# A change to a kernel

A Trainium2 kernel in raw Bass. Each change is traced through the code before it is run; then its result is given, and at the end why.

## The inputs

From the reference program:

~~~python
kernel_name = 'mk_decoder_preln_d2_seqx_r4_52ee72'
~~~

The reference program's inputs, by name, type and shape:

~~~text
x: float32 [2, 512, 512]
ctx_2048: float32 [2, 1024, 512]
L0_attn_Wq: float32 [512, 512]
L0_attn_Wk: float32 [512, 512]
L0_attn_Wv: float32 [512, 512]
L0_attn_Wo: float32 [512, 512]
L0_xattn_wq: float32 [512, 512]
L0_xattn_bq: float32 [512]
L0_xattn_wkv: float32 [1024, 512]
L0_xattn_bkv: float32 [1024]
L0_xattn_wp: float32 [512, 512]
L0_xattn_bp: float32 [512]
L0_ffn_wg: float32 [8, 512]
L0_ffn_w1: float32 [8, 512, 704]
L0_ffn_w2: float32 [8, 352, 512]
L1_attn_w_project: float32 [1536, 512]
L1_attn_w_out: float32 [512, 512]
L1_xattn_q_w: float32 [512, 2048]
L1_xattn_q_b: float32 [2048]
L1_xattn_k_w: float32 [512, 2048]
L1_xattn_k_b: float32 [2048]
L1_xattn_v_w: float32 [512, 2048]
L1_xattn_v_b: float32 [2048]
L1_xattn_ki_w: float32 [512, 2048]
L1_xattn_ki_b: float32 [2048]
L1_xattn_vi_w: float32 [512, 2048]
L1_xattn_vi_b: float32 [2048]
L1_xattn_o_w: float32 [2048, 512]
L1_xattn_o_b: float32 [512]
L1_xattn_nq_s: float32 [2048]
L1_xattn_nkt_s: float32 [2048]
L1_xattn_nki_s: float32 [2048]
L1_ffn_sw1: float32 [2, 512, 352]
L1_ffn_sb1: float32 [2, 352]
L1_ffn_sw2: float32 [2, 352, 512]
L1_ffn_sb2: float32 [2, 512]
L1_ffn_rw1: float32 [32, 512, 352]
L1_ffn_rb1: float32 [32, 352]
L1_ffn_rw2: float32 [32, 352, 512]
L1_ffn_rb2: float32 [32, 512]
L1_ffn_router_w: float32 [512, 32]
L1_ffn_router_b: float32 [32]
~~~

## The kernel

This version passes the check below. Parts that the changes do not touch are left out, as marked.

~~~python
from contextlib import ExitStack
import numpy as np
import concourse.bass as bass
from concourse import mybir
P = 128
B, S, D = 2, 512, 512
T = B * S
NT = T // P
KC = D // P
H = 16
DH = D // H
HPC = P // DH
CTX = 1024
NE0, NE1, NSH = 8, 32, 2
TOP0, TOP1 = 2, 6
F = 352
FCH = [(0, 128), (128, 128), (256, 96)]
DX = 128
INNER = H * DX
NIMG = 257
LN_EPS = 1e-5
RMS_EPS = 1e-6
TOPK_EPS = 1e-20
MASKED = -1.0e30
ROUND = 12582912.0
# ... lines 26 to 31 stand in the diff
class Stage:
    def __init__(self, nc, name):
        self.nc, self.name, self.stack, self.sems = nc, name, ExitStack(), []
    def sbuf(self, name, shape, dt=F32):
        return self.stack.enter_context(self.nc.sbuf_tensor(f"{self.name}_{name}", shape, dt))
    def sem(self, name):
        s = self.nc.alloc_semaphore(f"{self.name}_{name}")
        self.sems.append(s)
        return s
    def __enter__(self):
        return self
    def __exit__(self, *exc):
        if exc[0] is None:
# ... lines 45 to 52 left out
        cast = st.sem("cast")
        with nc.Block() as block:
            @block.sync
            def _(sp):
                sp.dma_start(g.x[:, :, :], x.rearrange("(t p) d -> p t d", p=P)).then_inc(loaded, 16)
                sp.dma_start(g.ident[:, :], ident).then_inc(loaded, 16)
                sp.dma_start(g.ones[:, :], ones).then_inc(loaded, 16)
            @block.vector
            def _(dve):
                dve.wait_ge(loaded, 48)
                nc.vector.tensor_copy(g.ident16[:, :], g.ident[:, :]).then_inc(cast, 1)
                nc.vector.memset(g.ln_eps[:, :], LN_EPS).then_inc(cast, 1)
                nc.vector.memset(g.rms_eps[:, :], RMS_EPS).then_inc(cast, 1)
                dve.wait_ge(cast, 3)
def layer_norm(nc, g, name, turn=True, rows_dram=None):
    with Stage(nc, name) as st:
# ... lines 69 to 72 left out
        xn = st.sbuf("xn", [P, NT, D]) if turn else g.xt[:, :, :].rearrange("p k (a d) -> p (k a) d", d=D)
# ... lines 74 to 76 left out
        with nc.Block() as block:
            if rows_dram is not None:
                @block.sync
                def _(sp):
                    for half in range(2):
                        a, b = half * NT // 2, (half + 1) * NT // 2
                        sp.wait_ge(normed, b)
                        sp.dma_start(rows_dram[a * P:b * P, :].rearrange("(t p) d -> p t d", p=P),
                                     xn[:, a:b, :]).then_inc(rows_stored, 16)
                    sp.wait_ge(rows_stored, 32)
            @block.vector
            def _(dve):
# ... lines 89 to 96 left out
                for t in range(NT):
                    nc.vector.tensor_scalar(xn[:, t, :], g.x[:, t, :], mv[:, t, 0:1], rstd[:, t:t + 1],
                                            ALU.subtract, ALU.mult).then_inc(normed, 1)
            @block.scalar
            def _(act):
                act.wait_ge(mean_done, NT)
                nc.scalar.activation(std[:, :], mv[:, :, 1], ACT.Sqrt, bias=g.ln_eps[:, 0:1]).then_inc(std_done, 1)
                for t in range(NT if turn else 0):
                    act.wait_ge(turned, t + 1)
                    nc.scalar.activation(g.xt[:, :, t * P:(t + 1) * P],
                                         g.ps[:, t % 4, :].rearrange("p (k c) -> p k c", k=KC),
                                         ACT.Copy).then_inc(copied, 1)
            @block.tensor
            def _(pe):
                for t in range(NT if turn else 0):
                    pe.wait_ge(normed, t + 1)
                    if t >= 4:
                        pe.wait_ge(copied, t - 3)
                    for k in range(KC):
                        mm = nc.tensor.transpose(g.ps[:, t % 4, k * P:(k + 1) * P], xn[:, t, k * P:(k + 1) * P],
                                                 g.ident[:, :])
                    mm.then_inc(turned, 1)
def self_attention(nc, g, name, wqkv, wo, rope, mask):
    with Stage(nc, name) as st:
        qt = st.sbuf("qt", [P, B * KC, S])
        kt = st.sbuf("kt", [P, B * KC, S])
        v = st.sbuf("v", [P, B * KC, S // P, P])
        ot = st.sbuf("ot", [P, B * KC, S])
# ... lines 125 to 127 left out
        with Stage(nc, name + "_proj") as pr:
            project_self(nc, g, pr, wqkv, rope, qt, kt, v, wos, wo, wo_loaded, masks, mask)
        with Stage(nc, name + "_core") as co:
            attention_core(nc, g, co, qt, kt, v, ot, S // P, masks)
        with Stage(nc, name + "_out") as ou:
            made, added = ou.sem("made"), ou.sem("added")
            with nc.Block() as block:
                @block.tensor
                def _(pe):
                    pe.wait_ge(wo_loaded, 16)
                    for t in range(NT):
                        b, s = divmod(t * P, S)
                        if t >= 4:
                            pe.wait_ge(added, t - 3)
                        for k in range(KC):
                            mm = nc.tensor.matmul(g.ps[:, t % 4, :], ot[:, b * KC + k, s:s + P], wos[:, k, :],
                                                  start=(k == 0), stop=(k == KC - 1))
                        mm.then_inc(made, 1)
                @block.vector
                def _(dve):
                    for t in range(NT):
                        dve.wait_ge(made, t + 1)
                        nc.vector.tensor_tensor(g.x[:, t, :], g.x[:, t, :], g.ps[:, t % 4, :],
                                                ALU.add).then_inc(added, 1)
def project_self(nc, g, st, wqkv, rope, qt, kt, v, wos, wo, wo_loaded, masks, mask):
# ... lines 153 to 155 left out
    units = [(c, b, dst, part) for part, dst in enumerate((qt, kt)) for c in range(KC) for b in range(B)]
    RAW = 3
    if rope:
        cos, sin, swap = st.sbuf("cos", [P, S]), st.sbuf("sin", [P, S]), st.sbuf("swap", [P, P])
        raw, rc, rs = st.sbuf("raw", [P, RAW, S]), st.sbuf("rc", [P, 2, S]), st.sbuf("rs", [P, 2, S])
# ... lines 161 to 163 left out
    with nc.Block() as block:
        @block.sync
        def _(sp):
            for part in range(3):
                sp.dma_start(w[:, :, part * D:(part + 1) * D],
                             wqkv[:, part * D:(part + 1) * D].rearrange("(k p) n -> p k n", p=P)).then_inc(w_loaded, 16)
                if rope and part == 0:
                    sp.dma_start(cos[:, :], rope[0]).then_inc(r_loaded, 16)
                    sp.dma_start(sin[:, :], rope[1]).then_inc(r_loaded, 16)
                    sp.dma_start(swap[:, :], rope[2]).then_inc(r_loaded, 16)
            sp.dma_start(wos[:, :, :], wo.rearrange("(k p) n -> p k n", p=P)).then_inc(wo_loaded, 16)
            sp.dma_start(masks[:, :], mask).then_inc(wo_loaded, 16)
            sp.wait_ge(wo_loaded, 32)
        @block.tensor
        def _(pe):
# ... lines 179 to 186 left out
            for j, (c, b, dst, part) in enumerate(units):
# ... lines 188 to 191 left out
                for k in range(KC):
                    mm = nc.tensor.matmul(g.ps[:, j % 4, :], w[:, k, part * D + c * P:part * D + (c + 1) * P],
                                          g.xt[:, k, b * S:(b + 1) * S], start=(k == 0), stop=(k == KC - 1))
# ... lines 195 to 199 left out
            for t in range(NT):
                if t >= 2:
                    pe.wait_ge(v_copied, t - 1)
                for k in range(KC):
                    mm = nc.tensor.matmul(g.ps[:, 6 + t % 2, :], g.xt[:, k, t * P:(t + 1) * P], w[:, k, 2 * D:3 * D],
# ... lines 205 to 207 left out
        def _(act):
            for j, (c, b, dst, part) in enumerate(units):
# ... lines 210 to 213 left out
                out = raw[:, j % RAW, :] if rope else dst[:, b * KC + c, :]
                nc.scalar.activation(out, g.ps[:, j % 4, :], ACT.Copy,
                                     scale=DH ** -0.5 if part == 0 else 1.0).then_inc(copied, 1)
            for t in range(NT):
                b, kb = divmod(t, S // P)
                act.wait_ge(v_made, t + 1)
                nc.scalar.activation(v[:, b * KC:(b + 1) * KC, kb, :],
                                     g.ps[:, 6 + t % 2, :].rearrange("p (c d) -> p c d", c=KC),
                                     ACT.Copy).then_inc(v_copied, 1)
        if rope:
            @block.gpsimd
            def _(pool):
                pool.wait_ge(r_loaded, 48)
                for j in range(len(units)):
                    pool.wait_ge(copied, j + 1)
                    if j >= 2:
                        pool.wait_ge(rotated, j - 1)
                    nc.gpsimd.tensor_tensor(rc[:, j % 2, :], raw[:, j % RAW, :], cos[:, :],
                                            ALU.mult).then_inc(cos_done, 1)
            @block.vector
            def _(dve):
                dve.wait_ge(r_loaded, 48)
                for j, (c, b, dst, part) in enumerate(units):
                    dve.wait_ge(swapped, j + 1)
                    nc.vector.tensor_tensor(rs[:, j % 2, :], g.ps[:, 4 + j % 2, :], sin[:, :],
                                            ALU.mult).then_inc(sin_done, 1)
                    dve.wait_ge(sin_done, j + 1)
                    dve.wait_ge(cos_done, j + 1)
                    nc.vector.tensor_tensor(dst[:, b * KC + c, :], rc[:, j % 2, :], rs[:, j % 2, :],
                                            ALU.add).then_inc(rotated, 1)
def attention_core(nc, g, st, qt, kt, v, ot, nkt, masks=None):
    causal = masks is not None
    NI, U, QB = B * KC, HPC * (S // P), S // P
    NK = nkt * P
    SB = 4 if causal else 2
    sbank = (lambda k: k % SB) if causal else (lambda k: 2 * (k % SB))
# ... lines 250 to 258 stand in the diff
    max_done = st.sem("max_done")
    exp_done = st.sem("exp_done")
    rinv_done = st.sem("rinv_done")
    prob_done = st.sem("prob_done")
    turned = [st.sem(f"turned{n}") for n in range(HALVES)]
# ... lines 264 to 271 stand in the diff
        return g.ps[:, sbank(k):sbank(k) + (1 if causal else 2), :].rearrange("p a n -> p (a n)")[:, 0:n]
# ... lines 273 to 278 stand in the diff
                u = U * i + k
# ... lines 280 to 292 stand in the diff
                                              stop=True)
                    mm.then_inc(scores, 1)
                kk = k - SKEW
                if first and kk < 0:
                    return
                w = u - SKEW
                if not tail or kk < U:
                    wq = kk % QB
                    pe.wait_ge(prob_done, w + 1)
                    for half in range(HALVES):
                        if causal:
                            if not (first and kk < 2):
                                pe.wait_ge(pt_done[0], w - 1)
# ... lines 306 to 310 left out
                        for n, j in enumerate(tiles):
                            mm = nc.tensor.transpose(g.ps[:, t_bank(kk, half), n * P:(n + 1) * P],
                                                     prob[:, kk % PR, j * P:(j + 1) * P], g.ident[:, :])
                        mm.then_inc(turned[half], 1)
                if kk % QB == 0 and not (first and kk == 0):
                    hh = (kk // QB - 1) % HPC
                    heads = HPC * i + kk // QB
# ... lines 318 to 321 left out
                        pe.wait_ge(ot_done, i)
                    for j in range(nkt):
                        a = j * P if causal else 0
                        mm = nc.tensor.matmul(g.ps[hh * DH:(hh + 1) * DH, 6, a:S], vm[:, j, hh * DH:(hh + 1) * DH],
                                              pt[:, hh % 2, j, a:S], start=(j == 0), stop=(j == nkt - 1))
                    mm.then_inc(pv_done, 1)
            for k in range(U):
                step(0, k, first=True)
            with pe.Fori(1, NI) as i:
                for k in range(U):
                    step(i, k)
            for k in range(U, U + SKEW + 1):
# ... lines 334 to 340 stand in the diff
                    nc.vector.tensor_reduce(nmax[:, k % PR:k % PR + 1], s_ps(k, width(k % QB)), X_AXIS, ALU.max,
                                            negate=True).then_inc(max_done, 1)
                if not (first and k < 1) and k <= U:
                    dve.wait_ge(exp_done, u)
                    s = (k - 1) % PR
                    nc.vector.reciprocal(rinv[:, s:s + 1], rsum[:, s:s + 1]).then_inc(rinv_done, 1)
                kk = k - SKEW
                if (first and kk < 0) or kk >= U:
# ... lines 349 to 354 stand in the diff
                n = wq + 1 if causal else 4
# ... lines 356 to 366 stand in the diff
        def _(act):
# ... lines 368 to 376 stand in the diff
                            act.wait_ge(turned[half], u - PR + 1)
                    s = k % PR
# ... lines 379 to 384 stand in the diff
                    hh, wq = divmod(kk % U, QB)
                    act.wait_ge(turned[1], w + 1)
                    if wq == 0 and not (first and hh < 2):
                        act.wait_ge(pv_done, HPC * i + kk // QB - 1)
                    nc.scalar.activation(pt[:, hh % 2, 4:8, wq * P:(wq + 1) * P],
                                         g.ps[:, t_bank(kk, 1), :].rearrange("p (j q) -> p j q", j=4),
# ... lines 391 to 409 stand in the diff
                u = U * i + k
                h, qb = divmod(k, QB)
                n = width(qb)
                pool.wait_ge(rinv_done, u + 1)
# ... lines 414 to 433 stand in the diff
                step(0, k, first=True)
            with pool.Fori(1, NI - 1) as i:
                for k in range(U):
                    step(i, k)
            for k in range(U):
                step(NI - 1, k, last=True)
def cross_attention0(nc, g, name, ctxt, wq, bq_cols, wkvt, bk_cols, bkv, wp, bp):
    xn = g.xt[:, :, :].rearrange("p k (a d) -> p (k a) d", d=D)
    NKT = CTX // P
    with Stage(nc, name) as st:
        qt = st.sbuf("qt", [P, B * KC, S])
        kt = st.sbuf("kt", [P, B * KC, CTX])
# ... lines 446 to 448 left out
        with Stage(nc, name + "_proj") as pr:
            project_cross0(nc, g, pr, xn, ctxt, wq, bq_cols, wkvt, bk_cols, bkv, wp, qt, kt, v, wpt, wp_scale)
        ot = st.sbuf("ot", [P, B * KC, S])
        with Stage(nc, name + "_core") as co:
            attention_core(nc, g, co, qt, kt, v, ot, NKT)
        with Stage(nc, name + "_out") as ou:
            output_cross0(nc, g, ou, ot, wpt, wp_scale, bp)
def project_cross0(nc, g, st, xn, ctxt, wq, bq_cols, wkvt, bk_cols, bkv, wp, qt, kt, v, wpt, wp_scale):
    NKT = CTX // P
    NCH = B * CTX // 512
    RING = 2
# ... lines 460 to 492 left out
    with nc.Block() as block:
        @block.sync
        def _(sp):
            sp.dma_start(wkv[:, :, 0:D], wkvt[:, 0:D].rearrange("(k p) n -> p k n", p=P)).then_inc(wkv_loaded, 16)
            for n in range(NCH):
# ... lines 498 to 503 left out
                if n == 0:
# ... lines 505 to 509 left out
                    for n, src in enumerate((wq, wp)):
                        sp.dma_start(w_rows[n][:, :, :], src.rearrange("(c p) n -> p c n", p=P)).then_inc(w_loaded[n], 16)
        @block.vector
        def _(dve):
# ... lines 514 to 540 left out
            nc.vector.tensor_scalar(bqss[:, :], bqs[:, :], DH ** -0.5, None, ALU.mult).then_inc(bias_done, 1)
# ... lines 542 to 559 left out
            for j in range(2 * KC):
# ... lines 561 to 564 left out
                nc.vector.scalar_tensor_tensor(qs[:, j % 2, :], g.ps[:, j % 4, :], wq_scale[:, c:c + 1],
                                               xs_row[:, b * S:(b + 1) * S], ALU.mult, ALU.mult).then_inc(q_scaled, 1)
        @block.scalar
        def _(act):
            def keys(n):
                b, half = divmod(n, CTX // 512)
                for c in range(KC):
                    m = KC * n + c
                    act.wait_ge(k_made, m + 1)
                    nc.scalar.activation(kt[:, b * KC + c, half * 512:(half + 1) * 512], g.ps[:, m % 4, :], ACT.Identity,
                                         bias=bks[:, c:c + 1]).then_inc(k_done, 1)
            def whole(first, n):
                for j in range(first, first + n):
                    act.wait_ge(clipped, j + 1)
                    nc.scalar.activation(jobs[j][1], rounded[:, j % 2, :], ACT.Copy, bias=-ROUND).then_inc(ints, 1)
            def turn(n, dst):
                act.wait_ge(turned, n + 1)
                nc.scalar.activation(dst, g.ps[:, 6 + n % 2, 0:256].bitcast(BF16).rearrange("p (k c) -> p k c", k=KC),
                                     ACT.Copy).then_inc(turned_done, 1)
# ... lines 584 to 591 left out
            for n, c in enumerate(range(KC)):
# ... lines 593 to 597 left out
            for n in range(2):
                act.wait_ge(row_made, 4 * (n + 1))
                nc.scalar.activation(xs_row[:, n * 512:(n + 1) * 512], g.ps[:, 4 + n, :], ACT.Copy).then_inc(row_done, 1)
            act.wait_ge(bias_done, 1)
            for j in range(2 * KC):
                c, b = divmod(j, B)
                act.wait_ge(q_scaled, j + 1)
                nc.scalar.activation(qt[:, b * KC + c, :], qs[:, j % 2, :], ACT.Identity, bias=bqss[:, c:c + 1],
                                     scale=DH ** -0.5).then_inc(q_done, 1)
        @block.tensor
        def _(pe):
# ... lines 609 to 627 left out
            for n, (_, whole, _) in enumerate(jobs):
# ... lines 629 to 643 left out
            for j in range(2 * KC):
# ... lines 645 to 647 left out
                for k in range(KC):
                    mm = nc.tensor.matmul(g.ps[:, j % 4, :], wqt[:, k, c * P:(c + 1) * P],
                                          xqt[:, k, b * S:(b + 1) * S], start=(k == 0), stop=(k == KC - 1))
                mm.then_inc(q_made, 1)
def output_cross0(nc, g, st, ot, wpt, wp_scale, bp):
# ... lines 653 to 660 left out
    rows, tops, scaled, inverted = st.sem("rows"), st.sem("tops"), st.sem("scaled"), st.sem("inverted")
# ... lines 662 to 665 left out
    with nc.Block() as block:
        @block.sync
        def _(sp):
            sp.dma_start(bps[:, :], bp.partition_broadcast(P)).then_inc(b_loaded, 16)
        @block.gpsimd
        def _(pool):
            pool.wait_ge(b_loaded, 16)
            for t in range(NT):
                nc.gpsimd.tensor_tensor(g.x[:, t, :], g.x[:, t, :], bps[:, :], ALU.add).then_inc(biased, 1)
# ... lines 675 to 683 left out
        def _(pe):
# ... lines 685 to 689 left out
            for t in range(NT):
                b, s = divmod(t * P, S)
                for k in range(KC):
                    mm = nc.tensor.transpose(g.ps[:, t, k * P:(k + 1) * P], ot[:, b * KC + k, s:s + P], g.ident[:, :])
                mm.then_inc(rows, 1)
# ... lines 695 to 708 left out
        def _(dve):
# ... lines 710 to 712 left out
            for t in range(NT):
                dve.wait_ge(rows, t + 1)
# ... lines 715 to 736 left out
        def put(act, t):
            act.wait_ge(turned, t + 1)
            nc.scalar.activation(oqt[:, t, :, :],
                                 g.ps[:, t % 2, 0:256].bitcast(BF16).rearrange("p (k c) -> p k c", k=KC),
                                 ACT.Copy).then_inc(turned_done, 1)
        @block.scalar
        def _(act):
            act.wait_ge(row_made, 1)
            nc.scalar.activation(ws_row[:, :], g.ps[:, 7, :], ACT.Copy).then_inc(row_done, 1)
            for t in range(NT):
                act.wait_ge(clipped, t + 1)
                nc.scalar.activation(o_int[:, t, :], rounded[:, t, :], ACT.Copy, bias=-ROUND).then_inc(ints, 1)
                if t >= 1:
                    put(act, t - 1)
            put(act, NT - 1)
def router(nc, g, st, name, wr, bias, experts, top_k, gates, iota_e, pick, best):
# ... lines 753 to 761 left out
    loaded, made, exped, step = st.sem("loaded"), st.sem("made"), st.sem("exped"), st.sem("step")
    shape = [P, NT, experts]
    def over(a):
        return a.rearrange("p (t o) -> p t o", o=1).to_broadcast(shape)
    with nc.Block() as block:
        @block.sync
        def _(sp):
            sp.dma_start(w[:, :, :], wr.rearrange("(k p) e -> p k e", p=P)).then_inc(loaded, 16)
            sp.dma_start(iota[:, :], iota_e[0:experts].partition_broadcast(P)).then_inc(loaded, 16)
            if bias is not None:
                sp.dma_start(bs[:, :], bias.partition_broadcast(P)).then_inc(loaded, 16)
        @block.tensor
        def _(pe):
            pe.wait_ge(loaded, 32 if bias is None else 48)
            for t in range(NT):
                for k in range(KC):
                    mm = nc.tensor.matmul(g.ps[:, 0, t * experts:(t + 1) * experts], g.xt[:, k, t * P:(t + 1) * P],
                                          w[:, k, :], start=(k == 0), stop=(k == KC - 1))
            mm.then_inc(made, 1)
        @block.scalar
        def _(act):
            act.wait_ge(step, 3)
            nc.scalar.activation(logit[:, :, :], logit[:, :, :], ACT.Exp).then_inc(exped, 1)
        @block.vector
        def _(dve):
# ... lines 787 to 800 left out
            then(nc.vector.tensor_tensor(logit[:, :, :], logit[:, :, :], over(top[:, :]), ALU.subtract))
# ... lines 802 to 821 left out
def experts_all_tokens(nc, g, st, w1, w2, experts, gates, gated, b1_rows=None, b2_rows=None, pool_work=None):
# ... lines 823 to 845 left out
    with nc.Block() as block:
        @block.sync
        def _(sp):
# ... lines 849 to 862 left out
            if experts > 2:
                with sp.Fori(1, experts // 2) as i:
# ... lines 865 to 868 left out
            def _(pool):
                pool_work(pool)
        @block.tensor
        def _(pe):
            def expert(i, slot, first=False):
                e = 2 * i + slot
                pe.wait_ge(w1_loaded[slot], 16 * i + 16)
                for u in range(HU):
# ... lines 877 to 881 left out
                    for part in range(2 if gated else 1):
                        for k in range(KC):
                            mm = nc.tensor.matmul(g.ps[0:fn, bank(u, part), :],
                                                  w1s[slot][:, k, part * F + f0:part * F + f0 + fn],
                                                  g.xt[:, k, half * 512:(half + 1) * 512], start=(k == 0),
# ... lines 887 to 889 left out
                for t in range(NT):
# ... lines 891 to 894 left out
                    for f, (f0, fn) in enumerate(FCH):
# ... lines 896 to 898 left out
            if not gated:
                pe.wait_ge(b_loaded, 32)
                for f, (f0, fn) in enumerate(FCH):
# ... lines 902 to 916 left out
            if experts > 2:
                with pe.Fori(1, experts // 2) as i:
# ... lines 919 to 921 left out
        def _(act):
            if not gated:
                act.wait_ge(b_turned, 1)
                for f, (f0, fn) in enumerate(FCH):
                    if f != 1:
                        a, n = (0, 2) if f == 0 else (2, 1)
                        nc.scalar.activation(b1t[0:fn, a:a + n, :],
                                             g.ps[0:fn, 0, a * experts:(a + n) * experts].rearrange(
                                                 "p (f e) -> p f e", f=n), ACT.Copy).then_inc(b_done, 1)
                nc.scalar.activation(gt[:, :], g.ps[0:experts, 1:3, :].rearrange("p a n -> p (a n)"),
                                     ACT.Copy).then_inc(b_done, 1)
            def expert(i, slot, first=False):
                e = 2 * i + slot
                if not gated:
                    for rows, lo, hi in ((P, 0, NF - 1), (FCH[-1][1], NF - 1, NF)):
                        nc.scalar.activation(b1[0:rows, slot, lo:hi],
                                             b1t[0:rows, lo:hi, bass.ds(e, 1)].rearrange("p f o -> p (f o)"),
                                             ACT.Copy).then_inc(b1_put, 1)
# ... lines 940 to 957 left out
            if experts > 2:
                with act.Fori(1, experts // 2) as i:
# ... lines 960 to 962 left out
        def _(dve):
# ... lines 964 to 988 left out
            if experts > 2:
                with dve.Fori(1, experts // 2) as i:
# ... lines 991 to 995 left out
def place_tokens(nc, g, st, a, experts, top_k, pick, places, block_row, blocks, zeros_stored, table):
# ... lines 997 to 1011 left out
    loaded, step, ranked, zeroed = st.sem("loaded"), st.sem("step"), st.sem("ranked"), st.sem("zeroed")
    with nc.Block() as block:
        @block.sync
        def _(sp):
            sp.dma_start(earlier[:, :], a["earlier"]).then_inc(loaded, 16)
            sp.dma_start(iota[:, :], a["iota"].partition_broadcast(P)).then_inc(loaded, 16)
            sp.wait_ge(zeroed, 1)
            sp.dma_start(table.rearrange("(p n) o -> p (n o)", p=P), zeros[:, :]).then_inc(zeros_stored, 16)
        @block.gpsimd
        def _(pool):
            nc.gpsimd.memset(zeros[:, :], 0.0).then_inc(zeroed, 1)
# ... lines 1023 to 1036 left out
        def _(dve):
# ... lines 1038 to 1060 left out
            then(nc.vector.tensor_tensor(begin[:, :], end[:, :], need[:, :], ALU.subtract))
# ... lines 1062 to 1080 left out
def place_tokens_back(nc, g, st, table, blocks, scattered, top_k, index):
    rows = st.sbuf("rows", [blocks, P])
    loaded, turned, done = st.sem("loaded"), st.sem("turned"), st.sem("done")
    with nc.Block() as block:
        @block.sync
        def _(sp):
            sp.wait_ge(scattered, 16 * top_k * NT)
            sp.dma_start(rows[:, :], table.rearrange("(n p) o -> n (p o)", p=P)).then_inc(loaded, 16)
        @block.tensor
        def _(pe):
            pe.wait_ge(loaded, 16)
            nc.tensor.transpose(g.ps[:, 0, 0:blocks], rows[:, :], g.ident[0:blocks, 0:blocks]).then_inc(turned, 1)
        @block.vector
        def _(dve):
            dve.wait_ge(turned, 1)
            nc.vector.tensor_copy(index[:, :], g.ps[:, 0, 0:blocks]).then_inc(done, 1)
            dve.wait_ge(done, 1)
def experts_by_block(nc, g, st, w1, w2, b1_cols, gated, blocks, block_row, index, rows_dram, y_dram):
# ... lines 1099 to 1126 left out
    def rings(eng, step, before=None, after=None):
        for s in range(R):
            step(0, s, first=True)
        with eng.Fori(1, NR - 1) as i:
            for s in range(R):
                step(i, s)
        for s in range(R):
            step(NR - 1, s, last=(s == R - 1))
    with nc.Block() as block:
        @block.sync
        def _(sp):
            def step(i, s, first=False, last=False):
                j = R * i + s
                if not first:
                    sp.wait_ge(y_made, j - R + 1)
                e = sp.value_load(block_row[0:1, bass.ds(j, 1)], min_val=0, max_val=w1.shape[0] - 1)
                sp.dma_start(w1s[s][:, :, :], w1[e, :, :].rearrange("(k p) f -> p k f", p=P)).then_inc(w_loaded[s], 16)
                sp.dma_start(w2s[s][:, 0:2, :], w2[e, 0:256, :].rearrange("(c p) n -> p c n", p=P)).then_inc(w_loaded[s], 16)
                sp.dma_start(w2s[s][0:FCH[2][1], 2, :], w2[e, 256:F, :]).then_inc(w_loaded[s], 16)
                if not gated:
                    sp.dma_start(b1s[:, s, :], b1_cols[e, :, :]).then_inc(w_loaded[s], 16)
            rings(sp, step)
        @block.gpsimd
        def _(pool):
            def put(i, s):
                nc.gpsimd.tensor_copy(idx[:, s:s + 1], index[:, bass.ds(R * i + s, 1)]).then_inc(idx_put, 1)
            def step(i, s, first=False, last=False):
                j = R * i + s
                if not first or s == R - 1:
                    pool.wait_ge(x_turned, j - R + 2)
                pool.wait_ge(idx_put, j + 1)
                if s < R - 1:
                    put(i, s + 1)
                elif not last:
                    put(i + 1, 0)
                nc.gpsimd.indirect_dma_start(xg[:, s, :], None, rows_dram[:, :],
                                             bass.IndirectOffsetOnAxis(ap=idx[:, s:s + 1], axis=0)).then_inc(xg_loaded[s], 16)
# ... lines 1164 to 1166 left out
        def _(pe):
# ... lines 1168 to 1175 left out
            def outputs(i, s, free):
# ... lines 1177 to 1180 left out
                for f, (f0, fn) in enumerate(FCH):
# ... lines 1182 to 1184 left out
            def step(i, s, first=False, last=False):
                j = R * i + s
                if not last:
# ... lines 1188 to 1195 left out
                for half in range(2 if gated else 1):
                    for f, (f0, fn) in enumerate(FCH):
# ... lines 1198 to 1210 left out
        def _(act):
            def rows(i, s, free):
# ... lines 1213 to 1216 left out
                nc.scalar.activation(xgt[:, s % 2, :, :], g.ps[:, s % 2, :].rearrange("p (k c) -> p k c", k=KC),
                                     ACT.Copy).then_inc(xt_done, 1)
# ... lines 1219 to 1222 left out
            def step(i, s, first=False, last=False):
                j = R * i + s
                if not last:
                    if s < R - 1:
                        rows(i, s + 1, not (first and s < 1))
                    else:
                        rows(i + 1, 0, True)
                act.wait_ge(h_made, j + 1)
                free = not (first and s < 2)
                if gated:
                    if free:
                        act.wait_ge(h_done, HD * j - HD)
                    for rws, lo, hi in FULL:
                        nc.scalar.activation(silu[0:rws, s % 2, lo:hi, :],
                                             g.ps[0:rws, 2 + s % 2, lo * P:hi * P].rearrange("p (f c) -> p f c", f=hi - lo),
                                             ACT.Silu).then_inc(silu_done, 1)
                else:
# ... lines 1240 to 1242 left out
                    for f, (f0, fn) in enumerate(FCH):
# ... lines 1244 to 1249 left out
            rows(0, 0, False)
# ... lines 1251 to 1256 left out
        def _(dve):
# ... lines 1258 to 1263 left out
            def step(i, s, first=False, last=False):
                j = R * i + s
                if gated:
                    for n, (rws, lo, hi) in enumerate(FULL):
# ... lines 1268 to 1271 left out
                        nc.vector.tensor_tensor(ht[0:rws, s % 2, lo:hi, :],
                                                g.ps[0:rws, 4 + s % 2, lo * P:hi * P].rearrange("p (f c) -> p f c", f=hi - lo),
                                                silu[0:rws, s % 2, lo:hi, :], ALU.mult).then_inc(h_done, 1)
# ... lines 1275 to 1280 left out
def combine(nc, g, st, top_k, places, best, y_dram):
    RING = 8
    rows = st.sbuf("rows", [P, RING, D])
    loaded = [st.sem(f"loaded{n}") for n in range(RING)]
    added = st.sem("added")
    with nc.Block() as block:
        @block.gpsimd
        def _(pool):
            for n in range(top_k * NT):
                if n >= RING:
                    pool.wait_ge(added, n - RING + 1)
                nc.gpsimd.indirect_dma_start(rows[:, n % RING, :], None, y_dram[:, :],
                                             bass.IndirectOffsetOnAxis(ap=places[:, n:n + 1], axis=0)
                                             ).then_inc(loaded[n % RING], 16)
        @block.vector
        def _(dve):
            for n in range(top_k * NT):
                k, t = divmod(n, NT)
                dve.wait_ge(loaded[n % RING], 16 * (n // RING + 1))
                if k:
                    dve.wait_ge(added, n - NT + 1)
                nc.vector.scalar_tensor_tensor(g.x[:, t, :], rows[:, n % RING, :], best[:, t, k:k + 1], g.x[:, t, :],
                                               ALU.mult, ALU.add).then_inc(added, 1)
# ... lines 1304 to 1333 left out
                def _(sp):
                    sp.dma_start(ids[:, :], a["ids"]).then_inc(ids_loaded, 16)
                    sp.wait_ge(ids_loaded, 16)
                @block.vector
                def _(dve):
                    nc.vector.memset(even[:, :, :], 1.0 / NSH).then_inc(set_, 1)
                    dve.wait_ge(set_, 1)
# ... lines 1341 to 1351 left out
                def _(pool):
                    scatter(pool)
# ... lines 1354 to 1359 left out
def second_biases(nc, g, st, experts, gates, b2_rows):
# ... lines 1361 to 1364 left out
    with nc.Block() as block:
        @block.sync
        def _(sp):
            sp.dma_start(b2[:, :], b2_rows).then_inc(loaded, 16)
        @block.tensor
        def _(pe):
            for t in range(NT):
                mm = nc.tensor.transpose(g.ps[0:experts, t // 4, t % 4 * P:(t % 4 + 1) * P], gates[:, t, :], g.ident[:, :])
            mm.then_inc(turned, 1)
            pe.wait_ge(loaded, 16)
            pe.wait_ge(done, 1)
            for t in range(NT):
                if t >= 4:
                    pe.wait_ge(added, t - 3)
                nc.tensor.matmul(g.ps[:, 4 + t % 4, :], gt[:, t * P:(t + 1) * P], b2[:, :], start=True,
                                 stop=True).then_inc(made, 1)
        @block.scalar
        def _(act):
            act.wait_ge(turned, 1)
            nc.scalar.activation(gt[:, :], g.ps[0:experts, 0:2, :].rearrange("p a n -> p (a n)"),
                                 ACT.Copy).then_inc(done, 1)
        @block.vector
        def _(dve):
            for t in range(NT):
                dve.wait_ge(made, t + 1)
                nc.vector.tensor_tensor(g.x[:, t, :], g.x[:, t, :], g.ps[:, 4 + t % 4, :], ALU.add).then_inc(added, 1)
def cross_attention1(nc, g, name, a):
    NKT = CTX // P
    k_dram = nc.dram_tensor("k_raw", (B * H, P, CTX), F32, kind="Internal").ap()
    q_dram = nc.dram_tensor("q_raw", (B * H, P, S), F32, kind="Internal").ap()
# ... lines 1395 to 1416 left out
                def _(pool):
                    pool.wait_ge(o_loaded, 32)
                    for t in range(NT):
                        nc.gpsimd.tensor_tensor(g.x[:, t, :], g.x[:, t, :], bo[:, :], ALU.add).then_inc(biased, 1)
                @block.tensor
                def _(pe):
                    pe.wait_ge(o_loaded, 32)
                    for t in range(NT):
                        b, s = divmod(t * P, S)
                        if t >= 4:
                            pe.wait_ge(added, t - 3)
                        for h in range(H):
                            mm = nc.tensor.matmul(g.ps[:, t % 4, :], ot[:, b * H + h, s:s + P], wo[:, h, :],
                                                  start=(h == 0), stop=(h == H - 1))
                        mm.then_inc(made, 1)
                @block.vector
                def _(dve):
                    for t in range(NT):
                        dve.wait_ge(made, t + 1)
                        dve.wait_ge(biased, t + 1)
                        nc.vector.tensor_tensor(g.x[:, t, :], g.x[:, t, :], g.ps[:, t % 4, :],
                                                ALU.add).then_inc(added, 1)
def project_kq1(nc, g, st, a, ctx, ctx_loaded, k_dram, q_dram, rk, rq, k_scale):
# ... lines 1440 to 1454 left out
    squared, summed, zeroed = st.sem("squared"), st.sem("summed"), st.sem("zeroed")
    stored = [st.sem(f"stored{n}") for n in range(UH)]
    total, rooted, inverted, scaled = st.sem("total"), st.sem("rooted"), st.sem("inverted"), st.sem("scaled")
    with nc.Block() as block:
        @block.sync
        def _(sp):
            def load(h, slot, first=False):
                if not first:
                    sp.wait_ge(made, UH * (h - 1))
                for n, src in enumerate((ki_w, k_w, q_w)):
                    sp.dma_start(w[slot][:, n, :, :],
                                 src[:, bass.ds(h * DX, DX)].rearrange("(k p) n -> p k n", p=P)).then_inc(w_loaded[slot], 16)
            def store(h):
                for u in range(UH):
                    sp.wait_ge(done, UH * h + u + 1)
                    if u < 4:
                        b, half = divmod(u, 2)
                        dst = k_dram[h + b * H, :, half * 512:(half + 1) * 512]
                    else:
                        dst = q_dram[h + (u - 4) * H, :, :]
                    sp.dma_start(dst, raw[:, u, :]).then_inc(stored[u], 16)
# ... lines 1476 to 1531 left out
        def _(act):
            def head(i, slot, first=False):
                h = 2 * i + slot
                nc.scalar.activation(bias[:, slot, :], cols[:, :, bass.ds(h, 1)].rearrange("p n o -> p (n o)"),
                                     ACT.Copy).then_inc(bias_put, 1)
# ... lines 1537 to 1553 left out
            act.wait_ge(zeroed, 2)
# ... lines 1555 to 1563 left out
        def _(dve):
# ... lines 1565 to 1571 left out
            nc.vector.memset(eps_q[:, :], RMS_EPS * DX).then_inc(zeroed, 1)
# ... lines 1573 to 1582 left out
            for c in range(NS // 512):
                dve.wait_ge(rooted, c + 1)
                dst = rk[:, c * 512:(c + 1) * 512] if c < B * 2 else rq[:, (c - B * 2) * 512:(c - B * 2 + 1) * 512]
                nc.vector.reciprocal(dst, rms[:, c % 2, :]).then_inc(inverted, 1)
        @block.gpsimd
        def _(pool):
# ... lines 1589 to 1596 left out
            nc.gpsimd.memset(sums[:, :], 0.0).then_inc(zeroed, 1)
            pool.wait_ge(zeroed, 2)
# ... lines 1599 to 1603 left out
def project_v1(nc, g, st, a, ctx, v_dram):
    NKT = CTX // P
# ... lines 1606 to 1609 left out
    RING = 4
    w = [st.sbuf(f"w{n}", [P, 2, KC, 512]) for n in range(2)]
    bias = st.sbuf("bias", [P, 2, INNER])
    rows = st.sbuf("rows", [P, RING, 512])
# ... lines 1614 to 1617 left out
    with nc.Block() as block:
        @block.sync
        def _(sp):
            def load(n, slot, first=False):
                if not first:
                    sp.wait_ge(made, UT * (n - 1))
                for m, src in enumerate((a["L1_xattn_vi_w"], a["L1_xattn_v_w"])):
                    sp.dma_start(w[slot][:, m, :, :],
                                 src[:, bass.ds(n * 512, 512)].rearrange("(k p) n -> p k n", p=P)).then_inc(w_loaded[slot], 16)
            def store(n):
                for t in range(UT):
                    b, kb = divmod(t, NKT)
                    sp.wait_ge(done, UT * n + t + 1)
                    sp.dma_start(v_dram[bass.ds(n * HG + b * H, HG), kb, :, :].rearrange("h p d -> p h d"),
                                 rows[:, t % RING, :].rearrange("p (h d) -> p h d", h=HG)).then_inc(stored[t % RING], 16)
# ... lines 1633 to 1693 left out
def attention_core1(nc, g, st, a, k_dram, q_dram, v_dram, rk, rq, k_scale, ot, wo, bo, o_loaded):
    NKT, QB = CTX // P, S // P
    HP, U = 2, 2 * QB
    NI = B * H // HP
    NB = NI // B
    SB, SKEW, PR = 2, 2, 4
# ... lines 1700 to 1703 left out
    prob = g.xt
# ... lines 1705 to 1709 left out
    scores = st.sem("scores")
# ... lines 1711 to 1713 left out
    prob_done = st.sem("prob_done")
# ... lines 1715 to 1718 left out
    def s_ps(n):
        return g.ps[:, 2 * (n % SB):2 * (n % SB) + 2, :].rearrange("p a n -> p (a n)")
# ... lines 1721 to 1733 left out
    with nc.Block() as block:
        @block.sync
        def _(sp):
            def load(i, s, first=False):
                j = HP * i + s
                if not first:
                    sp.wait_ge(scores, QB * (j - 1))
# ... lines 1741 to 1754 left out
        def _(pe):
            def step(i, n, b=0, nb=0, first=False, tail=False):
                u = U * i + n
                s, qb = divmod(n % U, QB)
                if not tail:
# ... lines 1760 to 1767 left out
                    mm.then_inc(scores, 1)
# ... lines 1769 to 1772 left out
                if nn < U:
                    pe.wait_ge(prob_done, w + 1)
# ... lines 1775 to 1782 left out
                if nn % QB == 0 and not (first and nn == 0):
# ... lines 1784 to 1787 left out
                    pe.wait_ge(v_loaded[hs], 16 * (i + (nn // QB + 1) // HP))
# ... lines 1789 to 1798 left out
        def _(dve):
# ... lines 1800 to 1805 left out
            def step(i, n, b=0, nb=0, first=False, tail=False):
                u = U * i + n
                s, qb = divmod(n % U, QB)
                if not tail:
                    dve.wait_ge(scores, u + 1)
# ... lines 1811 to 1814 left out
                if not (first and n < 1) and n <= U:
                    dve.wait_ge(exp_done, u)
                    nc.vector.reciprocal(rinv[:, (n - 1) % PR, :], rsum[:, (n - 1) % PR, :]).then_inc(rinv_done, 1)
                nn = n - SKEW
                if not (first and nn < 0) and nn < U:
# ... lines 1820 to 1822 left out
                    if wq == 0 and not (first and nn // QB < HP):
                        dve.wait_ge(pv_done, HP * i + nn // QB - 1)
# ... lines 1825 to 1837 left out
        def _(act):
            def store(j, s):
                act.wait_ge(pv_done, j + 1)
                nc.scalar.activation(ot[:, j, :], g.ps[:, 6 + s, :], ACT.Copy).then_inc(ot_done, 1)
            def step(i, n, b=0, nb=0, first=False, tail=False):
                u = U * i + n
                if not tail:
                    act.wait_ge(max_done, u + 1)
                    if not (first and n < PR):
                        for half in range(2):
                            act.wait_ge(turned[half], u - PR + 1)
# ... lines 1849 to 1853 left out
                if not (first and nn < 0) and nn < U:
# ... lines 1855 to 1857 left out
                    if wq == 0 and not (first and nn // QB < HP):
                        act.wait_ge(pv_done, HP * i + nn // QB - 1)
                    nc.scalar.activation(pt[:, hs, 4:8, wq * P:(wq + 1) * P],
                                         g.ps[:, 5, :].rearrange("p (m q) -> p m q", m=4), ACT.Copy).then_inc(pt_done[1], 1)
# ... lines 1862 to 1872 left out
        def _(pool):
            def put_q(j, s, b, loads):
                pool.wait_ge(kq_loaded[s], 32 * loads)
                nc.gpsimd.tensor_tensor(q[:, s, :], q[:, s, :], rq[:, b * S:(b + 1) * S], ALU.mult).then_inc(q_done, 1)
            def step(i, n, b=0, nb=0, first=False):
                u = U * i + n
                s, qb = divmod(n, QB)
# ... lines 1880 to 1883 left out
                ins.then_inc(prob_done, 1)
# ... lines 1885 to 1897 left out
            def _(sp):
                sp.dma_start(out.rearrange("(t p) d -> p t d", p=P), g.x[:, :, :]).then_inc(stored, 16)
                sp.wait_ge(stored, 16)
# ... lines 1901 to 1903 left out
        def sb(name, shape, dt=F32):
            return stack.enter_context(nc.sbuf_tensor(name, shape, dt))
        g.x = sb("residual", [P, NT, D])
        g.xt = sb("normed", [P, KC, T])
# ... lines 1908 to 1985 left out
~~~

## The check

Each version is built for the chip and then run in the instruction-level simulator with its race detector on. The run must end, and the outputs must be finite and agree with the reference within bounds. A version can fail by a data race, a semaphore race, a deadlock, NaN or inf, wrong values, a read of memory that it has not written, or a refusal by the build. The simulator fills memory that was never written with NaN and refuses most reads of bytes that still belong to an earlier tile. The race detector takes semaphore waits and drains, with what follows from them, as order. Queue order serves between TensorE's matmuls and transposes, except in the row-tile case below; on another engine it does not order a compute instruction's write after an earlier compute instruction's read, whatever the distance. It also counts as data races, when nothing orders them, two engines on one PSUM bank and 32-partition quadrant, reads included; two matmuls from different row tiles of one tiling mode into one bank and quadrant; and two Pool instructions in which different Q7 cores both read or both write the same 16 partitions, the cores being counted from each operand's start partition. A wait on an engine's compute instruction covers its earlier compute instructions. Most reads of SBUF or PSUM bytes last written under another tensor's name are refused, padding included.

## Change 1, to the kernel above

~~~diff
--- before.py
+++ after.py
@@ -26,6 +26,7 @@
 ALU = mybir.AluOpType
 ACT = mybir.ActivationFunctionType
 F32 = mybir.dt.float32
+F32R = mybir.dt.float32r
 BF16 = mybir.dt.bfloat16
 U32 = mybir.dt.uint32
 X_AXIS = mybir.AxisListType.X
@@ -250,9 +251,16 @@
     SKEW = 3 if causal else 2
     PR = 4
     HALVES = 1 if causal else 2
-    qm = st.sbuf("qm", [P, HPC, S])
+    SPLIT = U - 6
+    QK = [("q", qt, S), ("k", kt, NK)]
+    high = [st.sbuf(f"{c}_high", [P, n], F32R) for c, _, n in QK]
+    low = [st.sbuf(f"{c}_low", [P, n], F32R) for c, _, n in QK]
+    packed = [st.sbuf(f"{c}_packed", [P, HPC, n], F32R) for c, _, n in QK]
+    q_packed, k_packed = packed
+    ROWS = [(high[0], low[0], high[0], low[0]), (high[1], high[1], low[1], low[1])]
+    PACK = 16 * sum(len(r) for r in ROWS)
     vm = st.sbuf("vm", [P, nkt, P])
-    prob = st.sbuf("prob", [P, PR, NK])
+    prob = g.xt
     pt = st.sbuf("pt", [P, 2, nkt, S])
     nmax, rsum, rinv = st.sbuf("nmax", [P, PR]), st.sbuf("rsum", [P, PR]), st.sbuf("rinv", [P, PR])
     scores = st.sem("scores")
@@ -264,8 +272,9 @@
     pt_done = [st.sem(f"pt_done{n}") for n in range(HALVES)]
     pv_done = st.sem("pv_done")
     ot_done = st.sem("ot_done")
-    zeroed = st.sem("zeroed")
-    qm_done = st.sem("qm_done")
+    high_done = st.sem("high_done")
+    low_done = st.sem("low_done")
+    packed_in = [st.sem(f"packed_in{h}") for h in range(HPC)]
     vm_done = st.sem("vm_done")
     width = (lambda qb: (qb + 1) * P) if causal else (lambda qb: NK)
     def s_ps(k, n):
@@ -273,6 +282,20 @@
     def t_bank(k, half):
         return 4 + k % 2 if causal else 4 + half
     with nc.Block() as block:
+        @block.sync
+        def _(sp):
+            def pack(i, first=False):
+                sp.wait_ge(low_done, 2 * i + 2)
+                for h in range(HPC):
+                    if not first:
+                        sp.wait_ge(scores, U * (i - 1) + QB * (h + 1))
+                    for rows, dst in zip(ROWS, packed):
+                        for r, src in enumerate(rows):
+                            sp.dma_start(dst[r * DH:(r + 1) * DH, h, :].bitcast(F32),
+                                         src[h * DH:(h + 1) * DH, :].bitcast(F32)).then_inc(packed_in[h], 16)
+            pack(0, first=True)
+            with sp.Fori(1, NI) as i:
+                pack(i)
         @block.tensor
         def _(pe):
             def step(i, k, first=False, tail=False):
@@ -280,13 +303,14 @@
                 h, qb = divmod(k, QB)
                 if not tail:
                     if qb == 0:
-                        pe.wait_ge(qm_done, HPC * i + h + 1)
+                        pe.wait_ge(packed_in[h], PACK * (i + 1))
                     if not (first and k < SB):
                         pe.wait_ge(exp_done, u - SB + 1)
                     n = width(qb)
                     for a in range(0, n, 512):
                         e = min(n, a + 512)
-                        mm = nc.tensor.matmul(s_ps(k, n)[:, a:e], qm[:, h, qb * P:(qb + 1) * P], kt[:, i, a:e],
+                        mm = nc.tensor.matmul(s_ps(k, n)[:, a:e], q_packed[:, h, qb * P:(qb + 1) * P],
+                                              k_packed[:, h, a:e],
                                               start=True, stop=not causal)
                     if causal:
                         mm = nc.tensor.matmul(s_ps(k, n)[:, qb * P:n], g.ident[:, :], masks[:, :], start=False,
@@ -334,7 +358,10 @@
                 step(NI - 1, k, tail=True)
         @block.vector
         def _(dve):
-            def step(i, k, first=False, tail=False):
+            def low_parts(i):
+                for (_, x, n), hi, lo in zip(QK, high, low):
+                    nc.vector.tensor_tensor(lo[:, :], x[:, i, :], hi[:, :], ALU.subtract).then_inc(low_done, 1)
+            def step(i, k, first=False, tail=False, last=False):
                 u = U * i + k
                 if not tail:
                     dve.wait_ge(scores, u + 1)
@@ -349,6 +376,8 @@
                     return
                 w = u - SKEW
                 hh, wq = divmod(kk % U, QB)
+                if k == SPLIT + 2 and not last:
+                    dve.wait_ge(high_done, 2 * i + 4)
                 dve.wait_ge(turned[0], w + 1)
                 if wq == 0 and not (first and hh < 2):
                     dve.wait_ge(pv_done, HPC * i + kk // QB - 1)
@@ -356,11 +385,17 @@
                 nc.vector.tensor_copy(pt[:, hh % 2, 0:n, wq * P:(wq + 1) * P],
                                       g.ps[:, t_bank(kk, 0), 0:n * P].rearrange("p (j q) -> p j q", j=n)
                                       ).then_inc(pt_done[0], 1)
+                if k == SPLIT + 2 and not last:
+                    low_parts(i + 1)
+            dve.wait_ge(high_done, 2)
+            low_parts(0)
             for k in range(U):
                 step(0, k, first=True)
-            with dve.Fori(1, NI) as i:
+            with dve.Fori(1, NI - 1) as i:
                 for k in range(U):
                     step(i, k)
+            for k in range(U):
+                step(NI - 1, k, last=True)
             for k in range(U, U + SKEW):
                 step(NI - 1, k, tail=True)
         @block.scalar
@@ -368,9 +403,15 @@
             def store(iters):
                 act.wait_ge(pv_done, HPC * iters)
                 nc.scalar.activation(ot[:, iters - 1, :], g.ps[:, 6, :], ACT.Copy).then_inc(ot_done, 1)
-            def step(i, k, first=False, tail=False):
+            def high_parts(i):
+                for (_, x, n), hi in zip(QK, high):
+                    nc.scalar.activation(hi[:, :], x[:, i, :], ACT.Copy).then_inc(high_done, 1)
+            def step(i, k, first=False, tail=False, last=False):
                 u = U * i + k
                 if not tail:
+                    if k == SPLIT and not last:
+                        for h in range(HPC):
+                            act.wait_ge(packed_in[h], PACK * (i + 1))
                     act.wait_ge(max_done, u + 1)
                     if not (first and k < PR):
                         for half in range(HALVES):
@@ -379,6 +420,8 @@
                     n = width(k % QB)
                     nc.scalar.activation(prob[:, s, 0:n], s_ps(k, n), ACT.Exp, bias=nmax[:, s:s + 1],
                                          accum_out=rsum[:, s:s + 1]).then_inc(exp_done, 1)
+                    if k == SPLIT and not last:
+                        high_parts(i + 1)
                 kk = k - SKEW
                 if not causal and not (first and kk < 0) and kk < U:
                     w = u - SKEW
@@ -391,19 +434,19 @@
                                          ACT.Copy).then_inc(pt_done[1], 1)
                 if k == SKEW + 2 and not first and not tail:
                     store(i)
+            high_parts(0)
             for k in range(U):
                 step(0, k, first=True)
-            with act.Fori(1, NI) as i:
+            with act.Fori(1, NI - 1) as i:
                 for k in range(U):
                     step(i, k)
+            for k in range(U):
+                step(NI - 1, k, last=True)
             for k in range(U, U + SKEW):
                 step(NI - 1, k, tail=True)
             store(NI)
         @block.gpsimd
         def _(pool):
-            def put_q(i, h):
-                nc.gpsimd.tensor_copy(qm[h * DH:(h + 1) * DH, h, :], qt[h * DH:(h + 1) * DH, i, :]).then_inc(qm_done, 1)
-                pool.wait_ge(qm_done, HPC * i + h + 1)
             def put_v(i, h):
                 nc.gpsimd.tensor_copy(vm[:, :, h * DH:(h + 1) * DH], v[:, i, :, h * DH:(h + 1) * DH]).then_inc(vm_done, 1)
             def step(i, k, first=False, last=False):
@@ -414,20 +457,12 @@
                 nc.gpsimd.tensor_tensor(prob[:, k % PR, 0:n], prob[:, k % PR, 0:n],
                                         rinv[:, k % PR:k % PR + 1].to_broadcast([P, n]), ALU.mult).then_inc(prob_done, 1)
                 if qb == QB - 1:
-                    if not last:
-                        pool.wait_ge(scores, u + 1)
-                        pool.wait_ge(prob_done, u + 1)
-                        put_q(i + 1, h)
                     if h == 0 and not first:
                         pool.wait_ge(pv_done, HPC * i)
                         put_v(i, HPC - 1)
                     if h > 0 and not last:
                         pool.wait_ge(pv_done, HPC * i + h)
                         put_v(i + 1, h - 1)
-            nc.gpsimd.memset(qm[:, :, :], 0.0).then_inc(zeroed, 1)
-            pool.wait_ge(zeroed, 1)
-            for h in range(HPC):
-                put_q(0, h)
             for h in range(HPC):
                 put_v(0, h)
             for k in range(U):
~~~

### Trace

1. The hunks in order.
 - `F32R` is added.
 - In `attention_core`, `qm` goes. `high`, `low` and `packed` (all F32R) arrive, with `ROWS`, `PACK` and `SPLIT`. `prob` becomes `g.xt`.
 - Semaphores `zeroed` and `qm_done` go. `high_done`, `low_done` and `packed_in[0..3]` arrive.
 - A sync block issues `pack(i)`.
 - PE waits on `packed_in[h]` and multiplies `q_packed[:, h, ...]` by `k_packed[:, h, a:e]`.
 - DVE gains `low_parts`, a wait at `k == SPLIT + 2`, and a split-off last iteration.
 - ACT gains `high_parts`, waits at `k == SPLIT`, and a split-off last iteration.
 - Pool loses the memset, `put_q` and the waits with it.

2. Constants: DH = 32, HPC = 4, QB = 4, U = 16, NI = 8, SPLIT = 10. `ROWS` holds 2 × 4 sources, so PACK = 16 · 8 = 128. SKEW is 3 (causal) or 2.

3. Is the product still q·k? The q rows are high, low, high, low and the k rows are high, high, low, low, in 32-row groups. The sum over 128 rows is qh·kh + ql·kh + qh·kl + ql·kl = (qh+ql)(kh+kl). Before, `qm` was zero outside head h, so the product was that head's 32 rows against `kt`. The source slice `src[h * DH:(h + 1) * DH, :]` takes the same rows. Every one of the 128 rows of `dst[.., h, :]` is written (r = 0..3), so no NaN row is left. The residue stored in `low` restores most of the precision that rounding removes. Values agree.

4. First trip. ACT runs `high_parts(0)`: `high_done` = 2. DVE has `dve.wait_ge(high_done, 2)`, then `low_parts(0)`: `low_done` = 2. SP waits `low_done` ≥ 2·0+2 = 2, then issues 8 DMAs per head. PE at k=0 waits `packed_in[0]` ≥ 128, which is all eight at full count. The skill's DMA page says a partial count does not prove that data landed; here only the complete sum of the issued DMAs meets the wait. Can another trip's DMAs help meet it? Trip 1 for head 0 is issued only after `scores` ≥ 16·0+4, which lies behind that PE wait. Closed.

5. Middle trip, i = 3. ACT at k=10 waits each `packed_in[h]` ≥ 512, the total over trips 0..3, so all reads of `high` and `low` for i = 3 are complete. It then writes `high` for 4, taking `high_done` from 8 to 10. DVE at k=12 waits 2·3+4 = 10 and writes `low`, taking `low_done` from 8 to 10. SP in `pack(4)` waits 2·4+2 = 10. Counts match. The DVE overwrite of `low` after the DMA reads follows through ACT's wait. The ACT overwrite of `high` after DVE's `low_parts(3)` read follows through `low_done`, SP, the DMAs and `packed_in`.

6. Overwriting packed slots: `pack(4)`, head h, waits `scores` ≥ 48 + 4(h+1) with U·(i−1) = 48. That value counts heads 0..h of trip 3: each unit increments once on its last matmul, and that wait covers the earlier matmuls. For h=0 this is 52, exactly units 48..51, the readers of slot 0 in trip 3. Both q and k slots are indexed by h, so the one wait serves both.

7. Can it deadlock? ACT at (i, 10) needs `pack(i)`, head 3, which needs `scores` ≥ U·i, the end of the previous trip. PE reaches that before this ACT point. ACT also needs `max_done` for unit u, which DVE gives at its k=10, before its k=12 block. DVE at k=12 waits on ACT's k=10, whose `turned` need is u−3, four units back. PE's transposes for that unit need Pool's `prob_done`, which needs `rinv_done` from DVE at k ≤ 10. No edge points to DVE's k=12. Does DVE's early return skip the block? kk is 9 or 10 at k=12, so neither condition holds.

8. Last trip. DVE and ACT run `Fori(1, NI - 1)`, i = 1..6, each preparing i+1 up to 7, then i = 7 with `last=True` and no preparation. SP's `Fori(1, NI)` packs 1..7. PE waits `packed_in[h]` ≥ 1024 for all four heads at i=7, so no DMA outlives the block. ACT's `store(i)` at `k == SKEW + 2` still happens for i=7 because `first` and `tail` are false.

9. `prob = g.xt`: shape [P, KC, T] = [128, 4, 1024], and `PR` = 4 with NK of at most 1024. Who else holds those bytes? `project_self` reads `g.xt` and `project_cross0` reads it as `xn`, both in earlier blocks; the core runs in its own later block. `self_attention`'s output block reads `ot`, `wos` and `g.x`. The core writes `prob[:, s, 0:n]` with Exp before Pool and PE read it, for the same n in Pool and the same j range below n. Causal slots hold only 512 of 1024 columns, still inside. The name is one tensor, so no stale-name read. `output_cross0` prints `ot` and `wpt` as its sources; its parts left out cannot be checked, though its parameter list passes no `xn`.

10. Pool without `put_q`. The removed waits were `scores` u+1, `prob_done` u+1, `zeroed` and `qm_done`. Does anything remaining lean on them? The in-place `prob` multiply waits `rinv_done`. `put_v` touches only `v` and `vm` and waits `pv_done`. Later slot reuse goes through `prob_done`, PE `turned`, and ACT's `turned` wait. All remaining Pool operands start at partition 0, so no new core overlap arises.

11. Operand legality. DVE's `tensor_tensor` has both SBUF inputs starting in quadrant 0. ACT writes F32R from F32. The DMAs bitcast both sides to F32, so no cast is asked of HWDGE; the skill's DMA page says an F32R destination would always cast and casting is SWDGE only. Partition moves are through dim 0. PE operands are both F32R with outputs of at most 512 columns. The causal mask matmul adds F32 into the same fp32 bank with `start=False`, in PE order. Does a builder check require F32R matmul bytes to come from a rounding writer rather than an F32 DMA? The Trainium skill does not say; the bytes are in fact rounded by ACT and DVE.

12. Space, cross core, bytes per partition:
 - `g.x` 16384, `g.xt` 16384, `qt` 16384, `kt` 32768, `ot` 16384
 - `vm` 4096, `pt` 32768
 - `high` and `low` 6144 each, `packed` 8192 + 16384

 The printed sum is 172032. `v` is left out; at 8·8·128 fp32 it is 32768, giving 204800. The limit is about 208 KiB, so about 8,000 remain. `wpt`, if bf16 [128, 4, 512], takes 4096, and the 128×128 identities about 768 with `ones` perhaps 512 more. Some 2.6 KiB would remain. The allocations left out prevent a full total, but nothing printed exceeds the limit. The self core needs far less, since `kt`, `v` and `pt` halve.

13. Weighing: no race, count error or cycle was found. The riskiest new access is the DMA read of `low`/`high` against their rewrite for the next trip, closed by `act.wait_ge(packed_in[h], PACK * (i + 1))` and DVE's `high_done` wait. What is left is build risk, from the F32R producer rule and the thin space margin. The forecast is a pass.

Verdict before the run: it passes the check (chance of passing: 75 in 100).

### Result

The version passed the check.

## Why change 1 passed

A near version was refused by the build:

~~~text
ValueError: only gpsimd can initiate dmas that cast (dtypes that differ, or float32r to float32r), but attempted to cast in_=AP(tensor=SBTensorHandle(name='sa0_core_q_high', shape=VecI64([128, 512]), dtype=dt.float32r, base_partition=0, manual_sbuf_range=None, manual_base_name=None, donated_from=None), offset=0, ap=[[512, 32], [1, 512]], const_val=None, runtime_checks=(), dep_tracking_offset=None) to out=AP(tensor=SBTensorHandle(name='sa0_core_q_packed', shape=VecI64([128, 4, 512]), dtype=dt.float32r, base_partition=0, manual_sbuf_range=None, manual_base_name=None, donated_from=None), offset=0, ap=[[2048, 32], [1, 512]], const_val=None, runtime_checks=(), dep_tracking_offset=None)
[cut]
~~~

From that version to this one:

~~~diff
--- before.py
+++ after.py
@@ -292,6 +292,6 @@
                     for rows, dst in zip(ROWS, packed):
                         for r, src in enumerate(rows):
-                            sp.dma_start(dst[r * DH:(r + 1) * DH, h, :],
-                                         src[h * DH:(h + 1) * DH, :]).then_inc(packed_in[h], 16)
+                            sp.dma_start(dst[r * DH:(r + 1) * DH, h, :].bitcast(F32),
+                                         src[h * DH:(h + 1) * DH, :].bitcast(F32)).then_inc(packed_in[h], 16)
             pack(0, first=True)
             with sp.Fori(1, NI) as i:
~~~

Eight copies per head move that head's 32-row slices of `high` and `low` into the four 32-row groups of `q_packed` and `k_packed`, issued by `sp.dma_start`. All of these tiles are F32R. The line most easily wrong is the pair of `.bitcast(F32)` on `dst[r * DH:(r + 1) * DH, h, :]` and `src[h * DH:(h + 1) * DH, :]`. The near version differs only there, and the builder refused it with "only gpsimd can initiate dmas that cast (dtypes that differ, or float32r to float32r)", naming `sa0_core_q_high` and `sa0_core_q_packed`. The deciding rule is in that message, and the skill's DMA page agrees: a float32r destination always casts, and a cast needs SWDGE. With both views F32 the DMA is a plain copy, legal from SP, and leaves unchanged the bits that ACT's `high_parts` and DVE's `low_parts` wrote as F32R.

The order also holds. PE takes a head only at `packed_in[h]` ≥ 128(i+1), its complete total. SP rewrites a head's slot only after `scores` reaches U(i−1)+QB(h+1). ACT rewrites `high` only after all four `packed_in` totals, and DVE rewrites `low` after `high_done` ≥ 2i+4. The run with the race detector passed; a run on a chip was not run.

The trace in hindsight. Step 11 decided it: the DMAs bitcast both sides to F32, so SP is asked for no cast, which is exactly what the near version lacked. Steps 4 to 6 close the ordering; recounted, 8 · 16 = 128 per head and trip, 512 after four trips and 1024 after eight. Step 12's total rests on allocations left out and on an assumed bf16 `wpt`; its printed sum of 172032 recounts correctly. Step 9 leaned on the parameter list of `output_cross0`. The result settles three open doubts for the build and the simulator: the space fits, these F32R matmul operands, filled by an F32-viewed DMA from other SBUF tiles, are accepted, and nothing refused `prob = g.xt`.

To carry over. When tiles become float32r and are moved by a DMA from SP or ACT, check that both sides are viewed as float32, since float32r to float32r counts as a cast that only GpSimd may issue.
